# A change to a kernel

A Trainium2 kernel in raw Bass. Each change is traced through the code before it is run; then its result is given, and at the end why.

## The inputs

From the reference program:

~~~python
kernel_name = 'mk_conv_seq_d1_conv_nhwc768_a02469'
_drawn_inputs = setup_inputs
def setup_inputs(seed: int = 0):
    np.random.seed(seed)
    _w = jnp.asarray
    def _rec_inputs():
        import jax
        import jax.numpy as jnp
        _gk = jax.random.key(seed)
        x = -4.65e-05 + 0.9999 * jax.random.normal(jax.random.fold_in(_gk, 1), (4, 128, 128, 768), jnp.float32)
        return x
    x = _rec_inputs()
    def _L0_conv_setup():
        import jax, jax.numpy as jnp
        import numpy as np
        NUM_HEADS = 8
        HIDDEN_SIZE = 768
        BLOCK = HIDDEN_SIZE // NUM_HEADS
        FACTOR = 1
        LAMBDA = 0.01
        FRACTION = 1.0
        SCALE = 0.02
        def softshrink(x, lambd):
            return jnp.where(x > lambd, x - lambd, jnp.where(x < -lambd, x + lambd, jnp.zeros_like(x)))
        key = jax.random.key(seed)
        k = jax.random.split(key, 5)
        B, H, W = (4, 128, 128)
        x = jax.random.normal(k[0], (B, H, W, HIDDEN_SIZE), dtype=jnp.float32)
        w1 = SCALE * jax.random.normal(k[1], (2, NUM_HEADS, BLOCK, BLOCK * FACTOR), dtype=jnp.float32)
        b1 = SCALE * jax.random.normal(k[2], (2, NUM_HEADS, BLOCK * FACTOR), dtype=jnp.float32)
        w2 = SCALE * jax.random.normal(k[3], (2, NUM_HEADS, BLOCK * FACTOR, BLOCK), dtype=jnp.float32)
        b2 = SCALE * jax.random.normal(k[4], (2, NUM_HEADS, BLOCK), dtype=jnp.float32)
        return {'x': x, 'w1': w1, 'b1': b1, 'w2': w2, 'b2': b2}
    _L0_conv_all = _L0_conv_setup()
    _L0_conv_in = {k: v for k, v in _L0_conv_all.items() if k in ('w1', 'b1', 'w2', 'b2', )}
    del _L0_conv_all
    return {
        "x": x,
        "L0_conv_w1": _L0_conv_in["w1"],
        "L0_conv_b1": _L0_conv_in["b1"],
        "L0_conv_w2": _L0_conv_in["w2"],
        "L0_conv_b2": _L0_conv_in["b2"],
    }
def setup_inputs(seed=0):
    import zlib
    import numpy as np
    out = dict(_drawn_inputs(seed))
    spreads = {}
    factors = {'L0_conv_b1': 200.0, 'L0_conv_b2': 200.0}
    for name, (base, spread) in spreads.items():
        noise = np.random.default_rng([zlib.crc32(name.encode()), seed]).standard_normal(out[name].shape)
        drawn = base * np.exp(spread * noise) if base else spread * noise
        out[name] = jnp.asarray(drawn.astype(out[name].dtype))
    for name, factor in factors.items():
        out[name] = (out[name] * factor).astype(out[name].dtype)
    return out
~~~

## The kernel

This version passes the check below.

~~~python
import concourse.bass as bass
from concourse import mybir
from contextlib import ExitStack
def fourier_mixer_kernel(nc, x, w1, b1, w2, b2, f_x, g_h_high, g_h_rest, g_w, mirror, turn,
                         chunk_of_slot, diagonal, out):
    F32, F32R, F16, BF16 = mybir.dt.float32, mybir.dt.float32r, mybir.dt.float16, mybir.dt.bfloat16
    I32 = mybir.dt.int32
    ALU = mybir.AluOpType
    ACT = mybir.ActivationFunctionType
    AX = mybir.AxisListType
    IMAGES, H, W, CHANNELS = x.shape
    HEADS, C = w1.shape[1], w1.shape[2]
    P = 128
    assert H == W == P
    HALF = P // 2
    LAMBDA = 0.01
    LEAST = 1e-30
    NCOS, NSIN = HALF + 1, HALF - 1
    GC = 4
    GROUPS = C // GC
    A_BANKS = 4
    CK = 4
    CHUNKS = [[0, HALF]] + [list(range(k, min(k + CK, HALF))) for k in range(1, HALF, CK)]
    NCH = len(CHUNKS)
    DK = 2
    MERGED = 1
    BANKS_OF = [[(0, 0, DK)]]
    for ks in CHUNKS[1:]:
        BANKS_OF.append([(1 + sum(map(len, BANKS_OF)) + i, k, min(DK, len(ks) - k))
                         for i, k in enumerate(range(0, len(ks), DK))])
    NB = 1 + sum(map(len, BANKS_OF))
    assert NB % 2 == 0
    NS = NCH
    SHARED_EXPONENT = 14
    EXPONENT_MASK = 0x7F800000
    SCALE_BITS = (2 * 127 + SHARED_EXPONENT) << 23
    E_BANKS = 4
    LOADS = 4
    HL = H // LOADS
    PAIRS = HEADS // 2
    with ExitStack() as ctx:
        def sb(name, shape, dt=F32):
            return ctx.enter_context(nc.sbuf_tensor(name, shape, dt))
        def sem(name):
            return ctx.enter_context(nc.semaphore(name))
        tile = [sb(f"tile{s}", [P, H, C]) for s in range(2)]
        spec = sb("spec", [P, P + HALF, C])
        zs = sb("zs", [P, 1 + 2 * CK * C])
        real_zs = sb("real_zs", [P, 1 + 2 * 2 * C])
        real_z = real_zs[:, 1:].rearrange("p (r k c) -> p r k c", r=2, c=C)
        xs_u = sb("xs_u", [P, 2, CK * P])
        xs = xs_u[0:C, :, :].rearrange("c r (k m) -> c r k m", m=P)
        high = [sb(f"high{i}", [P, 2, CK * P], F32R) for i in range(2)]
        rest = [sb(f"rest{i}", [P, 2, CK * P], F32R) for i in range(2)]
        o_r = [sb(f"o_r{i}", [C + 1, CK, P]) for i in range(2)]
        o_u = [sb(f"o_u{i}", [P, CK * P]) for i in range(2)]
        o_i = [o[0:C, :].rearrange("c (k m) -> c k m", m=P) for o in o_u]
        us = [o_u[0][:, :], o_u[1][:, :], xs_u[:, 0, :], xs_u[:, 1, :]]
        us = [v.rearrange("p (c h) -> p c h", c=GC) for v in us]
        w1t = xs_u[0:C, 0, 0:2 * C].rearrange("c (r o) -> c r o", r=2)
        w1_high = sb("w1_high", [C, 3, C], F32R)
        w1_rest = sb("w1_rest", [C, 3, C], F32R)
        w2t = sb("w2t", [C + 1, 3, C])
        b1t = sb("b1t", [C, 2])
        fx = sb("fx", [P, P])
        gh_high = sb("gh_high", [P, P], F16)
        gh_rest = sb("gh_rest", [P, P], F16)
        gw = real_zs[:, 1:1 + P]
        gw_high = sb("gw_high", [P, P], F32R)
        gw_rest = sb("gw_rest", [P, P], F32R)
        mir = sb("mir", [P, 2, P])
        single = sb("single", [P, 10])
        low = single[:, 0:1]
        one = single[:, 1:2]
        started = single[:, 3:5]
        back = single[:, 5:6]
        sgn = single[:, 6:8]
        turned = single[:, 8:10]
        scales = sb("scales", [P, 4, NS])
        largest = scales[:, 0, :]
        top = scales[:, 1, :]
        power = scales[:, 2, :]
        scale = scales[:, 3, :]
        own = sb("own", [NS, NS], BF16)
        pick = sb("pick", [NS, P], BF16)
        diag = sb("diag", [NS, NS])
        psum = ctx.enter_context(nc.psum_tensor("banks", [P, 8, 512], F32))
        b_bank = [psum[:, i, :] for i in range(4)]
        c_bank = [psum[:, 4 + i, :] for i in range(2)]
        d_bank = [psum[:, 6 + i, :] for i in range(2)]
        e_bank = b_bank
        slot_scales = c_bank[0][:, 0:NS]
        consts_in = sem("consts_in")
        set_once = sem("set_once")
        x_loaded = [sem(f"x_loaded{s}") for s in range(2)]
        x_stored = [sem(f"x_stored{s}") for s in range(2)]
        w1_loaded = sem("w1_loaded")
        w2_loaded = sem("w2_loaded")
        w_high = sem("w_high")
        w_ready = sem("w_ready")
        g_high = sem("g_high")
        g_ready = sem("g_ready")
        a_done = sem("a_done")
        y_ready = sem("y_ready")
        b_done = sem("b_done")
        b_copied = sem("b_copied")
        combined = sem("combined")
        x_high = sem("x_high")
        x_ready = sem("x_ready")
        c_done = sem("c_done")
        o_ready = sem("o_ready")
        d_done = sem("d_done")
        above_ready = sem("above_ready")
        z_ready = sem("z_ready")
        turned_real = sem("turned_real")
        largest_ready = sem("largest_ready")
        top_ready = sem("top_ready")
        power_ready = sem("power_ready")
        scale_ready = sem("scale_ready")
        z_high = sem("z_high")
        z_split = sem("z_split")
        z_doubled = sem("z_doubled")
        own_ready = sem("own_ready")
        picked = sem("picked")
        back_ready = sem("back_ready")
        turned_ready = sem("turned_ready")
        e_done = sem("e_done")
        e_copied = sem("e_copied")
        combined_u = sem("combined_u")
        u_high = sem("u_high")
        u_ready = sem("u_ready")
        f_done = sem("f_done")
        added = sem("added")
        x_v = x.rearrange("b h w (g s c) -> b g s w h c", s=2, c=C)
        out_v = out.rearrange("b h w (g s c) -> b g s w h c", s=2, c=C)
        w1_v = w1.rearrange("r (g s) i o -> g s i r o", s=2)
        b1_v = b1.rearrange("r (g s) o -> g s o r", s=2)
        w2_v = w2.rearrange("r (g s) i o -> g s r i o", s=2)
        b2_v = b2.rearrange("r (g s) (a o) -> g s a r o", s=2, a=1)
        W2_DMAS = 4
        CONSTANTS = 8
        def parts(j, m):
            return d_bank[j % 2][:, 0:2 * m * C].rearrange("p (r c) -> p r c", r=2)
        def z_place(k, k0, m):
            if k == 0:
                return real_z.rearrange("p r k c -> p r (k c)")
            all_of = zs[:, 1:1 + 2 * len(CHUNKS[k]) * C].rearrange("p (r c) -> p r c", r=2)
            return all_of[:, :, k0 * C:(k0 + m) * C]
        def unscaled(i):
            m = len(CHUNKS[i]) if i else 1
            row = (zs if i else real_zs)[:, 0:1 + 2 * m * C]
            return row[:, 1:].rearrange("p (r c) -> p r c", r=2), row
        z_parts = spec[:, :, :].bitcast(F16).rearrange("p k (q c) -> p k q c", q=2)
        def z_slots(i, part):
            ky, m = (CHUNKS[i][0], len(CHUNKS[i])) if i else (0, 1)
            return z_parts[:, 0:P, part, :].rearrange("p (r k) c -> p r k c", r=2)[:, :, ky:ky + m, :]
        block = ctx.enter_context(nc.Block())
        @block.sync
        def _(sp):
            for dst, src in ((fx[:], f_x), (gh_high[:], g_h_high), (gh_rest[:], g_h_rest),
                             (gw, g_w), (mir[:], mirror), (sgn, turn), (pick[:], chunk_of_slot),
                             (diag[:], diagonal)):
                sp.dma_start(dst, src).then_inc(consts_in, 16)
            with sp.Fori(0, IMAGES) as b:
                with sp.Fori(0, PAIRS) as g:
                    t = b * PAIRS + g
                    for s in range(2):
                        n = t * 2 + s
                        sp.wait_ge(x_stored[s], t * (16 * LOADS) + 1)
                        for q in range(LOADS):
                            sp.dma_start(tile[s][:, q * HL:(q + 1) * HL, :],
                                         x_v[b, g, s, :, q * HL:(q + 1) * HL, :]).then_inc(x_loaded[s], 16)
                        sp.wait_ge(added, n * GROUPS + 1)
                        sp.dma_start(w1t, w1_v[g, s]).then_inc(w1_loaded, 16)
                        sp.dma_start(b1t[:], b1_v[g, s], allow_slow_non_contiguous=True).then_inc(w2_loaded, 16)
                        for r in range(2):
                            sp.dma_start(w2t[0:C, 1 + r, :], w2_v[g, s, r]).then_inc(w2_loaded, 16)
                        sp.dma_start(w2t[C:C + 1, 1:3, :], b2_v[g, s]).then_inc(w2_loaded, 16)
        @block.gpsimd
        def _(pool):
            nc.gpsimd.memset(low, -LAMBDA)
            nc.gpsimd.memset(one, 1.0)
            nc.gpsimd.memset(zs[:, 0:1], LEAST)
            nc.gpsimd.memset(real_zs[:, 0:1], LEAST).then_inc(set_once, 1)
            pool.wait_ge(set_once, 1)
            def double_z(n, i):
                pool.wait_ge(z_split, n * NS + (i + 1))
                nc.gpsimd.tensor_tensor(largest[:, i:i + 1], one, one, ALU.mult)
                ky, m = (CHUNKS[i][0], len(CHUNKS[i])) if i else (0, 1)
                nc.gpsimd.tensor_copy(spec[:, P + ky:P + ky + m, :],
                                      spec[:, ky:ky + m, :]).then_inc(z_doubled, 1)
            def find_top(n, i):
                pool.wait_ge(largest_ready, n * NS + (i + 1))
                nc.gpsimd.tensor_tensor(scale[:, i:i + 1], one, one, ALU.mult)
                nc.gpsimd.partition_all_reduce(top[:, i:i + 1], largest[:, i:i + 1], P,
                                               bass.bass_isa.ReduceOp.max).then_inc(top_ready, 1)
            def rest_u(n, g):
                q = g % E_BANKS
                pool.wait_ge(u_high, n * GROUPS + (g + 1))
                nc.gpsimd.tensor_tensor(rest[q % 2][:, q // 2, :], us[q].rearrange("p c h -> p (c h)"),
                                        high[q % 2][:, q // 2, :].bitcast(F32),
                                        ALU.subtract).then_inc(u_ready, 1)
            with pool.Fori(0, IMAGES * PAIRS) as t:
                for s in range(2):
                    n = t * 2 + s
                    find_top(n, 0)
                    find_top(n, 1)
                    for i in range(2, NS):
                        if i == 2:
                            double_z(n, 0)
                        double_z(n, i - 1)
                        find_top(n, i)
                    double_z(n, NS - 1)
                    for g in range(GROUPS):
                        rest_u(n, g)
        @block.tensor
        def _(pe):
            def stage_a(n, s):
                for g in range(GROUPS):
                    if g >= A_BANKS:
                        pe.wait_ge(y_ready, n * GROUPS + (g - A_BANKS + 1))
                    for c in range(GC):
                        last = nc.tensor.matmul(b_bank[g % A_BANKS][:, c * P:(c + 1) * P],
                                                tile[s][:, :, g * GC + c], fx[:], start=True, stop=True)
                    last.then_inc(a_done, 1)
            def stage_b(n, s, k):
                if k == 0:
                    pe.wait_ge(y_ready, (n + 1) * GROUPS)
                if k >= 2:
                    pe.wait_ge(combined, n * NCH + (k - 1))
                re, im = b_bank[2 * (k % 2)], b_bank[2 * (k % 2) + 1]
                for i, ky in enumerate(CHUNKS[k]):
                    last = nc.tensor.matmul(re[0:C, i * P:(i + 1) * P], spec[:, ky, :], fx[:],
                                            start=True, stop=True)
                    if k:
                        last = nc.tensor.matmul(im[0:C, i * P:(i + 1) * P], spec[:, HALF + ky, :], fx[:],
                                                start=True, stop=True)
                last.then_inc(b_done, 1)
            def stage_c(n, s, k):
                pe.wait_ge(x_ready, n * NCH + (k + 1))
                if k:
                    pe.wait_ge(o_ready, n * NCH + k)
                m = len(CHUNKS[k])
                hi, lo = high[k % 2][0:C, :, 0:m * P], rest[k % 2][0:C, :, 0:m * P]
                for o, mats in zip(c_bank, ((0, 2), (1, 0))):
                    terms = [(w, v[:, part, :]) for part, j in enumerate(mats) for w, v in
                             ((w1_high[:, j, :], hi), (w1_high[:, j, :], lo), (w1_rest[:, j, :], hi))]
                    for q, (w, v) in enumerate(terms):
                        last = nc.tensor.matmul(o[0:C, 0:m * P], w, v, start=q == 0, stop=q == len(terms) - 1)
                last.then_inc(c_done, 1)
            def stage_d(n, s, k):
                pe.wait_ge(o_ready, n * NCH + (k + 1))
                for j, k0, m in BANKS_OF[k]:
                    if j >= 2:
                        pe.wait_ge(z_ready, n * NB + (j - 1))
                    else:
                        pe.wait_ge(added, n * GROUPS + 1)
                    o = d_bank[j % 2][:, 0:2 * m * C].rearrange("p (r k c) -> p k r c", r=2, c=C)
                    for i in range(m):
                        nc.tensor.matmul(o[:, i], o_r[k % 2][:, k0 + i, :], w2t[:, 1:3, :], start=True, stop=False)
                        last = nc.tensor.matmul(o[:, i], o_i[k % 2][:, k0 + i, :], w2t[0:C, 0:2, :],
                                                start=False, stop=True)
                    last.then_inc(d_done, 1)
            def merge_real(n):
                pe.wait_ge(turned_real, n + 1)
                o = d_bank[MERGED % 2]
                pe.wait_ge(added, n * GROUPS + 1)
                even, odd = mir[:, 0, :], mir[:, 1, :]
                nc.tensor.matmul(o[:, 0:C], even, real_z[:, 0, 0, :], start=True, stop=False)
                nc.tensor.matmul(o[:, 0:C], odd, real_z[:, 1, 1, :], start=False, stop=True)
                nc.tensor.matmul(o[:, C:2 * C], even, real_z[:, 0, 1, :], start=True, stop=False)
                nc.tensor.matmul(o[:, C:2 * C], odd, real_z[:, 1, 0, :], start=False,
                                 stop=True).then_inc(d_done, 1)
            def spread_scales(n):
                pe.wait_ge(own_ready, n + 1)
                nc.tensor.matmul(slot_scales, pick[:], own[:], start=True, stop=True).then_inc(picked, 1)
            def stage_e(n, g):
                if g == 0:
                    pe.wait_ge(z_split, (n + 1) * NS)
                    pe.wait_ge(z_doubled, (n + 1) * NS)
                if g >= E_BANKS:
                    pe.wait_ge(combined_u, n * GROUPS + (g - E_BANKS + 1))
                o = e_bank[g % E_BANKS].rearrange("p (c h) -> p c h", c=GC)
                for c in range(GC):
                    for slots, cols in ((slice(0, P), slice(0, NCOS)), (slice(HALF, None), slice(NCOS, P))):
                        hi, lo = (z_parts[:, slots, part, g * GC + c] for part in range(2))
                        nc.tensor.matmul(o[:, c, cols], hi, gh_high[:, cols], start=True, stop=False)
                        nc.tensor.matmul(o[:, c, cols], hi, gh_rest[:, cols], start=False, stop=False)
                        last = nc.tensor.matmul(o[:, c, cols], lo, gh_high[:, cols], start=False, stop=True)
                last.then_inc(e_done, 1)
            def stage_f(n, g):
                pe.wait_ge(u_ready, n * GROUPS + (g + 1))
                if g >= 2:
                    pe.wait_ge(added, n * GROUPS + g)
                q = g % E_BANKS
                hi, lo = high[q % 2][:, q // 2, :], rest[q % 2][:, q // 2, :]
                nc.tensor.matmul(d_bank[g % 2], gw_high[:], hi, start=True, stop=False)
                nc.tensor.matmul(d_bank[g % 2], gw_high[:], lo, start=False, stop=False)
                nc.tensor.matmul(d_bank[g % 2], gw_rest[:], hi, start=False, stop=True).then_inc(f_done, 1)
            pe.wait_ge(consts_in, 16 * CONSTANTS)
            pe.wait_ge(g_ready, 1)
            pe.wait_ge(added, 1)
            with pe.Fori(0, IMAGES * PAIRS) as t:
                for s in range(2):
                    n = t * 2 + s
                    pe.wait_ge(x_loaded[s], (t + 1) * (16 * LOADS))
                    stage_a(n, s)
                    pe.wait_ge(w_ready, n + 2)
                    for k in range(-2, NCH):
                        if k + 2 < NCH:
                            stage_b(n, s, k + 2)
                        if 0 <= k + 1 < NCH:
                            stage_c(n, s, k + 1)
                        if k == 1:
                            merge_real(n)
                        if k >= 0:
                            stage_d(n, s, k)
                    spread_scales(n)
                    for g in range(-E_BANKS, GROUPS):
                        if g >= 0:
                            stage_f(n, g)
                        if g + E_BANKS < GROUPS:
                            stage_e(n, g + E_BANKS)
        @block.scalar
        def _(act):
            def copy_y(n, g):
                act.wait_ge(a_done, n * GROUPS + (g + 1))
                nc.scalar.activation(spec[:, 0:P, g * GC:(g + 1) * GC].rearrange("p k c -> p c k"),
                                     b_bank[g % A_BANKS][:, :].rearrange("p (c k) -> p c k", c=GC),
                                     ACT.Copy).then_inc(y_ready, 1)
            def copy_b(n, k):
                act.wait_ge(b_done, n * NCH + (k + 1))
                m = len(CHUNKS[k])
                sums = psum[0:C, 2 * (k % 2):2 * (k % 2) + 2, 0:m * P].rearrange("c r (k m) -> c r k m", k=m)
                if k:
                    act.wait_ge(x_ready, n * NCH + k)
                    nc.scalar.activation(xs[:, :, 0:m, 0:NCOS], sums[:, :, :, 0:NCOS],
                                         ACT.Copy).then_inc(b_copied, 1)
                else:
                    nc.scalar.activation(xs[:, 0, 0:m, 0:NCOS], sums[:, 0, :, 0:NCOS], ACT.Copy)
                    nc.scalar.activation(xs[:, 0, 0:m, NCOS:P], sums[:, 0, :, 1:HALF], ACT.Copy)
                    nc.scalar.activation(xs[:, 1, 0:m, 1:HALF], sums[:, 0, :, NCOS:P],
                                         ACT.Copy).then_inc(b_copied, 1)
            def split_x(n, k):
                act.wait_ge(combined, n * NCH + (k + 1))
                m = len(CHUNKS[k])
                nc.scalar.activation(high[k % 2][0:C, :, 0:m * P],
                                     xs[:, :, 0:m, :].rearrange("c r k m -> c r (k m)"),
                                     ACT.Copy).then_inc(x_high, 1)
            def relu(n, s, k):
                act.wait_ge(c_done, n * NCH + (k + 1))
                m = len(CHUNKS[k])
                for j, o in enumerate((o_r, o_i)):
                    last = nc.scalar.activation(o[k % 2][0:C, 0:m, :], c_bank[j][0:C, 0:m * P], ACT.Relu,
                                                bias=b1t[:, j:j + 1])
                last.then_inc(o_ready, 1)
            def shrink_above(n, k):
                if k >= 2:
                    act.wait_ge(z_split, n * NS + k)
                for j, k0, m in BANKS_OF[k]:
                    act.wait_ge(d_done, n * NB + (j + 1))
                    nc.scalar.activation(z_place(k, k0, m), parts(j, m), ACT.Relu,
                                         bias=low).then_inc(above_ready, 1)
            def split_z(n, i):
                act.wait_ge(scale_ready, n * NS + (i + 1))
                values, _ = unscaled(i)
                nc.scalar.activation(z_slots(i, 0), values.rearrange("p r (k c) -> p r k c", c=C), ACT.Copy,
                                     scale=scale[:, i:i + 1]).then_inc(z_high, 1)
            def copy_e(n, g):
                act.wait_ge(e_done, n * GROUPS + (g + 1))
                q = g % E_BANKS
                if g >= E_BANKS:
                    act.wait_ge(u_ready, n * GROUPS + (g - E_BANKS + 1))
                nc.scalar.activation(us[q][:, :, 0:NCOS],
                                     e_bank[q].rearrange("p (c h) -> p c h", c=GC)[:, :, 0:NCOS], ACT.Copy,
                                     scale=back).then_inc(e_copied, 1)
            def split_u(n, g):
                act.wait_ge(combined_u, n * GROUPS + (g + 1))
                q = g % E_BANKS
                if g >= E_BANKS:
                    act.wait_ge(f_done, n * GROUPS + (g - E_BANKS + 1))
                nc.scalar.activation(high[q % 2][:, q // 2, :], us[q].rearrange("p c h -> p (c h)"),
                                     ACT.Copy).then_inc(u_high, 1)
            act.wait_ge(set_once, 1)
            with act.Fori(0, IMAGES) as b:
                with act.Fori(0, PAIRS) as p:
                    t = b * PAIRS + p
                    for s in range(2):
                        n = t * 2 + s
                        for g in range(GROUPS):
                            copy_y(n, g)
                        act.wait_ge(w2_loaded, (n + 1) * (16 * W2_DMAS))
                        for k in range(-2, NCH):
                            if k + 2 < NCH:
                                copy_b(n, k + 2)
                            if k == 2:
                                split_z(n, 0)
                            if k >= 2:
                                split_z(n, k - 1)
                            if k + 2 < NCH:
                                split_x(n, k + 2)
                            if 0 <= k + 1 < NCH:
                                relu(n, s, k + 1)
                            if k >= 0:
                                shrink_above(n, k)
                        split_z(n, NS - 1)
                        act.wait_ge(back_ready, n + 1)
                        for g in range(GROUPS + 1):
                            if g < GROUPS:
                                copy_e(n, g)
                            if g:
                                split_u(n, g - 1)
                        act.wait_ge(added, (n + 1) * GROUPS + 1)
                        for q in range(LOADS):
                            act.dma_start(out_v[b, p, s, :, q * HL:(q + 1) * HL, :],
                                          tile[s][:, q * HL:(q + 1) * HL, :]).then_inc(x_stored[s], 16)
            for s in range(2):
                act.wait_ge(x_stored[s], 16 * LOADS * IMAGES * PAIRS + 1)
        @block.vector
        def _(dve):
            def split_w(n):
                dve.wait_ge(w1_loaded, (n + 1) * 16)
                nc.vector.tensor_copy(w1_high[:, 0:2, :], w1t[:])
                nc.vector.tensor_scalar(w1_high[:, 2, :], w1t[:, 1, :], -1.0, None, ALU.mult).then_inc(w_high, 1)
                dve.wait_ge(w_high, n + 1)
                nc.vector.tensor_tensor(w1_rest[:, 0:2, :], w1t[:], w1_high[:, 0:2, :].bitcast(F32), ALU.subtract)
                nc.vector.scalar_tensor_tensor(w1_rest[:, 2, :], w1t[:, 1, :], -1.0,
                                               w1_high[:, 2, :].bitcast(F32), ALU.mult, ALU.subtract)
                dve.wait_ge(w2_loaded, (n + 1) * (16 * W2_DMAS))
                nc.vector.tensor_scalar(w2t[0:C, 0, :], w2t[0:C, 2, :], -1.0, None, ALU.mult).then_inc(w_ready, 1)
            def sums_of(k, part):
                m = len(CHUNKS[k])
                other = b_bank[2 * (k % 2) + (1 - part if k else 0)][0:C, 0:m * P]
                return xs[:, part, 0:m, :], other.rearrange("c (k m) -> c k m", k=m)[:, :, NCOS:P]
            def combine_negative(n, k):
                dve.wait_ge(b_copied, n * NCH + (k + 1))
                (r, from_im), (i, from_re) = sums_of(k, 0), sums_of(k, 1)
                if k == 0:
                    nc.vector.memset(i[:, :, 0:NCOS:HALF], 0.0)
                    nc.vector.tensor_scalar(i[:, :, NCOS:P], from_re, -1.0, None, ALU.mult).then_inc(combined, 1)
                    return
                nc.vector.tensor_tensor(r[:, :, NCOS:P], r[:, :, 1:HALF], from_im, ALU.add)
                nc.vector.tensor_tensor(i[:, :, NCOS:P], i[:, :, 1:HALF], from_re, ALU.subtract)
            def combine_positive_real(n, k):
                r, from_im = sums_of(k, 0)
                nc.vector.tensor_tensor(r[:, :, 1:HALF], r[:, :, 1:HALF], from_im, ALU.subtract)
            def combine_positive_imag(n, k):
                i, from_re = sums_of(k, 1)
                nc.vector.tensor_tensor(i[:, :, 1:HALF], i[:, :, 1:HALF], from_re, ALU.add).then_inc(combined, 1)
            def rest_x(n, k):
                dve.wait_ge(x_high, n * NCH + (k + 1))
                m = len(CHUNKS[k])
                nc.vector.tensor_tensor(rest[k % 2][0:C, :, 0:m * P],
                                        xs[:, :, 0:m, :].rearrange("c r k m -> c r (k m)"),
                                        high[k % 2][0:C, :, 0:m * P].bitcast(F32),
                                        ALU.subtract).then_inc(x_ready, 1)
            def shrink(n, k):
                for j, k0, m in BANKS_OF[k]:
                    dve.wait_ge(above_ready, n * (NB - 1) + (j + 1 if j == 0 else j))
                    dst = z_place(k, k0, m)
                    nc.vector.scalar_tensor_tensor(dst, parts(j, m), LAMBDA, dst, ALU.add,
                                                   ALU.min).then_inc(z_ready, 1)
            def turn_real(n):
                dve.wait_ge(z_ready, n * NB + 1)
                nc.vector.tensor_scalar(real_z[:, 1, 1, :], real_z[:, 1, 1, :], -1.0, None,
                                        ALU.mult).then_inc(turned_real, 1)
            def copy_merged(n):
                dve.wait_ge(d_done, n * NB + (MERGED + 1))
                values, _ = unscaled(0)
                nc.vector.tensor_copy(values, parts(MERGED, 1)).then_inc(z_ready, 1)
            def find_largest(n, i):
                dve.wait_ge(z_ready, n * NB + (BANKS_OF[i][-1][0] + 1 if i else MERGED + 1))
                _, row = unscaled(i)
                nc.vector.tensor_reduce(largest[:, i:i + 1], row, AX.X, ALU.max,
                                        apply_absolute_value=True).then_inc(largest_ready, 1)
            def find_power(n, i):
                dve.wait_ge(top_ready, n * NS + (i + 1))
                nc.vector.tensor_scalar(power[:, i:i + 1].bitcast(I32), top[:, i:i + 1].bitcast(I32),
                                        EXPONENT_MASK, None, ALU.bitwise_and).then_inc(power_ready, 1)
            def find_scale(n, i):
                dve.wait_ge(power_ready, n * NS + (i + 1))
                nc.vector.tensor_scalar(scale[:, i:i + 1].bitcast(I32), power[:, i:i + 1].bitcast(I32),
                                        -1, SCALE_BITS, ALU.mult, ALU.add).then_inc(scale_ready, 1)
            def rest_z(n, i):
                dve.wait_ge(z_high, n * NS + (i + 1))
                values, _ = unscaled(i)
                hi, lo = z_slots(i, 0), z_slots(i, 1)
                for part in range(2):
                    last = nc.vector.scalar_tensor_tensor(
                        lo[:, part], values[:, part, :].rearrange("p (k c) -> p k c", c=C), scale[:, i:i + 1],
                        hi[:, part], ALU.mult, ALU.subtract)
                last.then_inc(z_split, 1)
            def scales_by_slot(n):
                nc.vector.tensor_tensor(own[:], power[0:NS, :], diag[:], ALU.mult).then_inc(own_ready, 1)
            def take_scales(n):
                dve.wait_ge(picked, n + 1)
                nc.vector.tensor_reduce(back, slot_scales, AX.X, ALU.add).then_inc(back_ready, 1)
                dve.wait_ge(back_ready, n + 1)
                nc.vector.tensor_scalar(turned, sgn, back, None, ALU.mult).then_inc(turned_ready, 1)
                dve.wait_ge(turned_ready, n + 1)
            def combine_u(n, g):
                dve.wait_ge(e_copied, n * GROUPS + (g + 1))
                o = us[g % E_BANKS]
                sin = e_bank[g % E_BANKS].rearrange("p (c h) -> p c h", c=GC)[:, :, NCOS:P]
                nc.vector.scalar_tensor_tensor(o[:, :, P - 1:HALF:-1], sin, turned[:, 1:2], o[:, :, 1:HALF],
                                               ALU.mult, ALU.add)
                nc.vector.scalar_tensor_tensor(o[:, :, 1:HALF], sin, turned[:, 0:1], o[:, :, 1:HALF],
                                               ALU.mult, ALU.add).then_inc(combined_u, 1)
            def add_x(n, s, g):
                dve.wait_ge(f_done, n * GROUPS + (g + 1))
                dst = tile[s][:, :, g * GC:(g + 1) * GC].rearrange("p h c -> p c h")
                nc.vector.tensor_tensor(dst, dst, d_bank[g % 2].rearrange("p (c h) -> p c h", c=GC),
                                        ALU.add).then_inc(added, 1)
            for i in range(2):
                nc.vector.memset(o_r[i][C:C + 1, :, :], 1.0).then_inc(x_stored[i], 1)
            nc.vector.memset(started[:, 0:1], 0.0).then_inc(added, 1)
            nc.vector.memset(started[:, 1:2], 0.0).then_inc(w_ready, 1)
            dve.wait_ge(consts_in, 16 * CONSTANTS)
            nc.vector.tensor_copy(gw_high[:], gw).then_inc(g_high, 1)
            dve.wait_ge(g_high, 1)
            nc.vector.tensor_tensor(gw_rest[:], gw, gw_high[:].bitcast(F32), ALU.subtract).then_inc(g_ready, 1)
            with dve.Fori(0, IMAGES * PAIRS) as t:
                for s in range(2):
                    n = t * 2 + s
                    split_w(n)
                    for k in range(-2, NCH):
                        if k + 2 < NCH:
                            combine_negative(n, k + 2)
                        if k == 2:
                            find_power(n, 0)
                        if k >= 2:
                            find_power(n, k - 1)
                        if 0 < k + 2 < NCH:
                            combine_positive_real(n, k + 2)
                        if k == 2:
                            find_scale(n, 0)
                        if k >= 2:
                            find_scale(n, k - 1)
                        if 0 < k + 2 < NCH:
                            combine_positive_imag(n, k + 2)
                        if k == 2:
                            rest_z(n, 0)
                        if k >= 2:
                            rest_z(n, k - 1)
                        if k + 2 < NCH:
                            rest_x(n, k + 2)
                        if k == 1:
                            copy_merged(n)
                            find_largest(n, 0)
                        if k >= 0:
                            shrink(n, k)
                        if k == 0:
                            turn_real(n)
                        if k >= 1:
                            find_largest(n, k)
                    find_power(n, NS - 1)
                    find_scale(n, NS - 1)
                    scales_by_slot(n)
                    rest_z(n, NS - 1)
                    take_scales(n)
                    for g in range(GROUPS + E_BANKS - 1):
                        if g < GROUPS:
                            combine_u(n, g)
                        if g >= E_BANKS - 1:
                            add_x(n, s, g - E_BANKS + 1)
_INS = ["x", "L0_conv_w1", "L0_conv_b1", "L0_conv_w2", "L0_conv_b2"]
def _tables(p):
    import ml_dtypes
    import numpy as np
    half = p // 2
    angle = 2 * np.pi * (np.outer(np.arange(p), np.arange(half + 1)) % p) / p
    cos, sin = np.cos(angle), np.sin(angle)
    kx = np.concatenate([np.arange(half + 1), -np.arange(1, half)])
    f_x = np.concatenate([cos[:, :half + 1], -sin[:, 1:half]], 1)
    back = 2 * np.pi * (np.outer(kx, np.arange(half + 1)) % p) / p
    g_h = np.concatenate([np.cos(back), np.sin(back)[:, 1:half]], 1)
    g_h_high = g_h.astype(np.float16)
    g_h_rest = (g_h - g_h_high).astype(np.float16)
    g_w = 2 * f_x.T / p ** 2
    g_w[0] /= 2
    g_w[half] /= 2
    partner = np.array([list(kx % p).index((-k) % p) for k in kx])
    same, swap = np.eye(p), np.eye(p)[partner]
    even, odd = (same + swap) / 2, (same - swap) / 2
    mirror = np.stack([even, odd.T], 1)
    turn = np.ones((p, 2))
    turn[:half, 0] = -1
    turn[half:, 1] = -1
    group = np.array([(k % half + 3) // 4 for k in range(p)])
    chunk_of_slot = (group[None, :] == np.arange(half // 4 + 1)[:, None])
    diagonal = np.eye(half // 4 + 1) * 2.0 ** -14
    out = {k: np.ascontiguousarray(v, np.float32) for k, v in
           dict(f_x=f_x, g_h_high=g_h_high, g_h_rest=g_h_rest, g_w=g_w, mirror=mirror, turn=turn,
                chunk_of_slot=chunk_of_slot, diagonal=diagonal).items()}
    out["g_h_high"], out["g_h_rest"] = g_h_high, g_h_rest
    out["chunk_of_slot"] = chunk_of_slot.astype(ml_dtypes.bfloat16)
    return out
def kernel(**inputs):
    import numpy as _np
    import concourse.bacc as _bacc
    from concourse import mybir as _mybir
    from concourse.bass_utils import run_bass_kernel_spmd as _run
    nc = _bacc.Bacc("TRN2", target_bir_lowering=False, num_devices=1)
    arrays, args = {}, []
    for name in _INS:
        arrays[f"in_{name}_dram"] = _np.ascontiguousarray(inputs[name])
    for name, a in _tables(128).items():
        arrays[f"const_{name}_dram"] = a
    for name, a in arrays.items():
        args.append(nc.dram_tensor(name, a.shape, _mybir.dt.from_np(a.dtype), kind="ExternalInput").ap())
    shape = inputs["x"].shape
    args.append(nc.dram_tensor("out_0_dram", shape, _mybir.dt.float32, kind="ExternalOutput").ap())
    fourier_mixer_kernel(nc, *args)
    r = _run(nc, [arrays], core_ids=[0])
    return r.results[0]["out_0_dram"]
~~~

## The check

Each version is built for the chip and then run in the instruction-level simulator with its race detector on. The run must end, and the outputs must be finite and agree with the reference within bounds. A version can fail by a data race, a semaphore race, a deadlock, NaN or inf, wrong values, a read of memory that it has not written, or a refusal by the build. The simulator fills memory that was never written with NaN and refuses most reads of bytes that still belong to an earlier tile.

## Change 1, to the kernel above

~~~diff
--- before.py
+++ after.py
@@ -31,6 +31,7 @@
     NB = 1 + sum(map(len, BANKS_OF))
     assert NB % 2 == 0
     NS = NCH
+    LATE = NCH - 2
     SHARED_EXPONENT = 14
     EXPONENT_MASK = 0x7F800000
     SCALE_BITS = (2 * 127 + SHARED_EXPONENT) << 23
@@ -49,6 +50,7 @@
         real_zs = sb("real_zs", [P, 1 + 2 * 2 * C])
         real_z = real_zs[:, 1:].rearrange("p (r k c) -> p r k c", r=2, c=C)
         xs_u = sb("xs_u", [P, 2, CK * P])
+        late_zs = xs_u[:, :, :].rearrange("p r k -> p (r k)")
         xs = xs_u[0:C, :, :].rearrange("c r (k m) -> c r k m", m=P)
         high = [sb(f"high{i}", [P, 2, CK * P], F32R) for i in range(2)]
         rest = [sb(f"rest{i}", [P, 2, CK * P], F32R) for i in range(2)]
@@ -57,7 +59,7 @@
         o_i = [o[0:C, :].rearrange("c (k m) -> c k m", m=P) for o in o_u]
         us = [o_u[0][:, :], o_u[1][:, :], xs_u[:, 0, :], xs_u[:, 1, :]]
         us = [v.rearrange("p (c h) -> p c h", c=GC) for v in us]
-        w1t = xs_u[0:C, 0, 0:2 * C].rearrange("c (r o) -> c r o", r=2)
+        w1t = real_zs[0:C, 1:1 + 2 * C].rearrange("c (r o) -> c r o", r=2)
         w1_high = sb("w1_high", [C, 3, C], F32R)
         w1_rest = sb("w1_rest", [C, 3, C], F32R)
         w2t = sb("w2t", [C + 1, 3, C])
@@ -83,6 +85,7 @@
         scale = scales[:, 3, :]
         own = sb("own", [NS, NS], BF16)
         pick = sb("pick", [NS, P], BF16)
+        picks = real_zs[0:NS, 1 + P:1 + 2 * P]
         diag = sb("diag", [NS, NS])
         psum = ctx.enter_context(nc.psum_tensor("banks", [P, 8, 512], F32))
         b_bank = [psum[:, i, :] for i in range(4)]
@@ -120,6 +123,7 @@
         z_high = sem("z_high")
         z_split = sem("z_split")
         z_doubled = sem("z_doubled")
+        last_doubled = sem("last_doubled")
         own_ready = sem("own_ready")
         picked = sem("picked")
         back_ready = sem("back_ready")
@@ -144,21 +148,23 @@
         def z_place(k, k0, m):
             if k == 0:
                 return real_z.rearrange("p r k c -> p r (k c)")
-            all_of = zs[:, 1:1 + 2 * len(CHUNKS[k]) * C].rearrange("p (r c) -> p r c", r=2)
-            return all_of[:, :, k0 * C:(k0 + m) * C]
+            return unscaled(k)[0][:, :, k0 * C:(k0 + m) * C]
         def unscaled(i):
             m = len(CHUNKS[i]) if i else 1
-            row = (zs if i else real_zs)[:, 0:1 + 2 * m * C]
+            row = (late_zs if i == NCH - 2 else zs if i else real_zs)[:, 0:1 + 2 * m * C]
             return row[:, 1:].rearrange("p (r c) -> p r c", r=2), row
         z_parts = spec[:, :, :].bitcast(F16).rearrange("p k (q c) -> p k q c", q=2)
         def z_slots(i, part):
             ky, m = (CHUNKS[i][0], len(CHUNKS[i])) if i else (0, 1)
             return z_parts[:, 0:P, part, :].rearrange("p (r k) c -> p r k c", r=2)[:, :, ky:ky + m, :]
+        def doubled(i):
+            ky, m = (CHUNKS[i][0], len(CHUNKS[i])) if i else (0, 1)
+            return z_parts[:, P + ky:P + ky + m, :, :], z_parts[:, ky:ky + m, :, :]
         block = ctx.enter_context(nc.Block())
         @block.sync
         def _(sp):
             for dst, src in ((fx[:], f_x), (gh_high[:], g_h_high), (gh_rest[:], g_h_rest),
-                             (gw, g_w), (mir[:], mirror), (sgn, turn), (pick[:], chunk_of_slot),
+                             (gw, g_w), (mir[:], mirror), (sgn, turn), (picks, chunk_of_slot),
                              (diag[:], diagonal)):
                 sp.dma_start(dst, src).then_inc(consts_in, 16)
             with sp.Fori(0, IMAGES) as b:
@@ -170,7 +176,7 @@
                         for q in range(LOADS):
                             sp.dma_start(tile[s][:, q * HL:(q + 1) * HL, :],
                                          x_v[b, g, s, :, q * HL:(q + 1) * HL, :]).then_inc(x_loaded[s], 16)
-                        sp.wait_ge(added, n * GROUPS + 1)
+                        sp.wait_ge(turned_ready, n + 1)
                         sp.dma_start(w1t, w1_v[g, s]).then_inc(w1_loaded, 16)
                         sp.dma_start(b1t[:], b1_v[g, s], allow_slow_non_contiguous=True).then_inc(w2_loaded, 16)
                         for r in range(2):
@@ -186,9 +192,7 @@
             def double_z(n, i):
                 pool.wait_ge(z_split, n * NS + (i + 1))
                 nc.gpsimd.tensor_tensor(largest[:, i:i + 1], one, one, ALU.mult)
-                ky, m = (CHUNKS[i][0], len(CHUNKS[i])) if i else (0, 1)
-                nc.gpsimd.tensor_copy(spec[:, P + ky:P + ky + m, :],
-                                      spec[:, ky:ky + m, :]).then_inc(z_doubled, 1)
+                nc.gpsimd.tensor_copy(*doubled(i)).then_inc(z_doubled, 1)
             def find_top(n, i):
                 pool.wait_ge(largest_ready, n * NS + (i + 1))
                 nc.gpsimd.tensor_tensor(scale[:, i:i + 1], one, one, ALU.mult)
@@ -208,9 +212,10 @@
                     for i in range(2, NS):
                         if i == 2:
                             double_z(n, 0)
-                        double_z(n, i - 1)
+                        if i < NS - 1:
+                            double_z(n, i - 1)
                         find_top(n, i)
-                    double_z(n, NS - 1)
+                    double_z(n, NS - 2)
                     for g in range(GROUPS):
                         rest_u(n, g)
         @block.tensor
@@ -277,12 +282,14 @@
             def stage_e(n, g):
                 if g == 0:
                     pe.wait_ge(z_split, (n + 1) * NS)
-                    pe.wait_ge(z_doubled, (n + 1) * NS)
                 if g >= E_BANKS:
                     pe.wait_ge(combined_u, n * GROUPS + (g - E_BANKS + 1))
                 o = e_bank[g % E_BANKS].rearrange("p (c h) -> p c h", c=GC)
-                for c in range(GC):
-                    for slots, cols in ((slice(0, P), slice(0, NCOS)), (slice(HALF, None), slice(NCOS, P))):
+                for slots, cols in ((slice(0, P), slice(0, NCOS)), (slice(HALF, None), slice(NCOS, P))):
+                    if g == 0 and cols.start:
+                        pe.wait_ge(z_doubled, (n + 1) * (NS - 1))
+                        pe.wait_ge(last_doubled, n + 1)
+                    for c in range(GC):
                         hi, lo = (z_parts[:, slots, part, g * GC + c] for part in range(2))
                         nc.tensor.matmul(o[:, c, cols], hi, gh_high[:, cols], start=True, stop=False)
                         nc.tensor.matmul(o[:, c, cols], hi, gh_rest[:, cols], start=False, stop=False)
@@ -355,8 +362,10 @@
                                                 bias=b1t[:, j:j + 1])
                 last.then_inc(o_ready, 1)
             def shrink_above(n, k):
-                if k >= 2:
-                    act.wait_ge(z_split, n * NS + k)
+                if k >= 2 and k != NCH - 2:
+                    act.wait_ge(z_split, n * NS + (k if k < NCH - 1 else k - 1))
+                if k == NCH - 2:
+                    act.wait_ge(x_ready, (n + 1) * NCH)
                 for j, k0, m in BANKS_OF[k]:
                     act.wait_ge(d_done, n * NB + (j + 1))
                     nc.scalar.activation(z_place(k, k0, m), parts(j, m), ACT.Relu,
@@ -393,16 +402,20 @@
                         for k in range(-2, NCH):
                             if k + 2 < NCH:
                                 copy_b(n, k + 2)
+                            elif k + 1 < NCH:
+                                relu(n, s, k + 1)
                             if k == 2:
                                 split_z(n, 0)
-                            if k >= 2:
+                            if 2 <= k < LATE:
                                 split_z(n, k - 1)
                             if k + 2 < NCH:
                                 split_x(n, k + 2)
-                            if 0 <= k + 1 < NCH:
-                                relu(n, s, k + 1)
+                                if k + 1 >= 0:
+                                    relu(n, s, k + 1)
                             if k >= 0:
                                 shrink_above(n, k)
+                            if k >= LATE:
+                                split_z(n, k - 1)
                         split_z(n, NS - 1)
                         act.wait_ge(back_ready, n + 1)
                         for g in range(GROUPS + 1):
@@ -455,6 +468,8 @@
                                         high[k % 2][0:C, :, 0:m * P].bitcast(F32),
                                         ALU.subtract).then_inc(x_ready, 1)
             def shrink(n, k):
+                if k == NCH - 2:
+                    nc.vector.memset(late_zs[:, 0:1], LEAST)
                 for j, k0, m in BANKS_OF[k]:
                     dve.wait_ge(above_ready, n * (NB - 1) + (j + 1 if j == 0 else j))
                     dst = z_place(k, k0, m)
@@ -497,7 +512,7 @@
                 nc.vector.tensor_reduce(back, slot_scales, AX.X, ALU.add).then_inc(back_ready, 1)
                 dve.wait_ge(back_ready, n + 1)
                 nc.vector.tensor_scalar(turned, sgn, back, None, ALU.mult).then_inc(turned_ready, 1)
-                dve.wait_ge(turned_ready, n + 1)
+                dve.wait_ge(turned_ready, n + 2)
             def combine_u(n, g):
                 dve.wait_ge(e_copied, n * GROUPS + (g + 1))
                 o = us[g % E_BANKS]
@@ -516,9 +531,12 @@
             nc.vector.memset(started[:, 0:1], 0.0).then_inc(added, 1)
             nc.vector.memset(started[:, 1:2], 0.0).then_inc(w_ready, 1)
             dve.wait_ge(consts_in, 16 * CONSTANTS)
+            nc.vector.tensor_copy(pick[:], picks)
             nc.vector.tensor_copy(gw_high[:], gw).then_inc(g_high, 1)
             dve.wait_ge(g_high, 1)
             nc.vector.tensor_tensor(gw_rest[:], gw, gw_high[:].bitcast(F32), ALU.subtract).then_inc(g_ready, 1)
+            dve.wait_ge(g_ready, 1)
+            nc.vector.memset(turned, 0.0).then_inc(turned_ready, 1)
             with dve.Fori(0, IMAGES * PAIRS) as t:
                 for s in range(2):
                     n = t * 2 + s
@@ -528,19 +546,19 @@
                             combine_negative(n, k + 2)
                         if k == 2:
                             find_power(n, 0)
-                        if k >= 2:
+                        if 2 <= k < NCH - 1:
                             find_power(n, k - 1)
                         if 0 < k + 2 < NCH:
                             combine_positive_real(n, k + 2)
                         if k == 2:
                             find_scale(n, 0)
-                        if k >= 2:
+                        if 2 <= k < NCH - 1:
                             find_scale(n, k - 1)
                         if 0 < k + 2 < NCH:
                             combine_positive_imag(n, k + 2)
                         if k == 2:
                             rest_z(n, 0)
-                        if k >= 2:
+                        if 2 <= k < LATE:
                             rest_z(n, k - 1)
                         if k + 2 < NCH:
                             rest_x(n, k + 2)
@@ -551,12 +569,18 @@
                             shrink(n, k)
                         if k == 0:
                             turn_real(n)
+                        if k == LATE:
+                            rest_z(n, k - 1)
                         if k >= 1:
                             find_largest(n, k)
-                    find_power(n, NS - 1)
-                    find_scale(n, NS - 1)
+                    for i in (NS - 2, NS - 1):
+                        find_power(n, i)
+                        find_scale(n, i)
                     scales_by_slot(n)
+                    rest_z(n, NS - 2)
                     rest_z(n, NS - 1)
+                    dve.wait_ge(z_split, (n + 1) * NS)
+                    nc.vector.tensor_copy(*doubled(NS - 1)).then_inc(last_doubled, 1)
                     take_scales(n)
                     for g in range(GROUPS + E_BANKS - 1):
                         if g < GROUPS:
@@ -565,7 +589,6 @@
                             add_x(n, s, g - E_BANKS + 1)
 _INS = ["x", "L0_conv_w1", "L0_conv_b1", "L0_conv_w2", "L0_conv_b2"]
 def _tables(p):
-    import ml_dtypes
     import numpy as np
     half = p // 2
     angle = 2 * np.pi * (np.outer(np.arange(p), np.arange(half + 1)) % p) / p
@@ -593,7 +616,6 @@
            dict(f_x=f_x, g_h_high=g_h_high, g_h_rest=g_h_rest, g_w=g_w, mirror=mirror, turn=turn,
                 chunk_of_slot=chunk_of_slot, diagonal=diagonal).items()}
     out["g_h_high"], out["g_h_rest"] = g_h_high, g_h_rest
-    out["chunk_of_slot"] = chunk_of_slot.astype(ml_dtypes.bfloat16)
     return out
 def kernel(**inputs):
     import numpy as _np
~~~

### Trace

1. Hunks in order.
- `LATE = NCH - 2`: a constant.
- `late_zs`: a view of all of `xs_u`.
- `w1t` moves from `xs_u` to `real_zs[0:C, 1:193]`.
- `picks`: fp32 staging in `real_zs[0:NS, 129:257]`.
- New semaphore `last_doubled`.
- `z_place`/`unscaled`: chunk `NCH - 2` goes to `late_zs`. `doubled(i)` gives fp16 views of the doubled slots.
- sync: the mask DMA lands in `picks`; the weight loads wait on `turned_ready` instead of `added`.
- gpsimd: `double_z` uses `doubled`; the last chunk is dropped there.
- tensor: `stage_e` puts the column half outermost and waits for the doubles only before the second half.
- scalar: new waits in `shrink_above`; `relu` and `split_z` move.
- vector: a memset of `late_zs`, a `turned_ready` count raised by one, a prologue copy, reordered power/scale/rest, and the last doubling.
- Tables: `chunk_of_slot` stays fp32.

2. Sizes. C=96, HALF=64; the chunks are [0,64], then 1-4 up to 57-60, then 61-63. So NCH=NS=17 and LATE=15. Chunk k≥1 has banks j=2k and 2k+1, and NB=34. Chunk 15 has four members and needs 1+768=769 columns of `xs_u`'s 1024. `real_zs` has 385 columns: `gw` uses 1..128, `picks` 129..256, `w1t` 1..192. No allocation grows.

3. Prologue. Do the bytes of `gw` and `picks` survive until they are read? DVE waits `consts_in` 128 and then copies `pick` and `gw_high`. It computes `gw_rest`, waits `g_ready`, and only then raises `turned_ready` to 1. SP's first `w1t` DMA waits `turned_ready >= 1`, so it follows all those reads. PE reads `pick` after `g_ready`, whose increment comes from a DVE instruction behind the copy. The table is [17,128] fp32 of zeros and ones, exact in bf16, and the DMA performs no cast. The pool's memset touches column 0 only.

4. `w1t` at trip n. SP waits n+1; with the initial increment this is `take_scales(n-1)`. Earlier uses of `real_zs` are the previous `w1t` load (closed by `w1_loaded` in `split_w`), `shrink_above(n-1, 0)` (closed by `above_ready` in `shrink`), `merge_real` (closed by `d_done` in `copy_merged`), `split_z(0)` (closed by `z_high` in `rest_z(0)`), and DVE's own reads and writes. All precede that increment. Can `shrink_above(n, 0)` overwrite `w1t` before `split_w(n)` has read it? It needs `d_done`, hence `stage_d`, which PE issues after `pe.wait_ge(w_ready, n + 2)`. That increment sits on the last instruction of `split_w`. Ordered.

5. `b1t` and `w2t` are also loaded earlier now, during the e/f phase of n-1. `relu(16)` reads `b1t` and raises `o_ready`; `stage_d(16)` waits it and reads `w2t`. `d_done` 34 then gates `shrink_above(16)`, which gates DVE's shrink, power and `turned_ready`. Both readers are finished. `w1_loaded` and `w2_loaded` for n+1 cannot start counting before `turned_ready` of n, by which time DVE and ACT have passed their waits for n.

6. `turned_ready` values: initial 1; n=0 ends at 2 and DVE waits `n + 2` = 2. At the last n=31 it ends at 33 and DVE waits 33. SP's last wait is 32. `combine_u` thus sees the fresh `turned`.

7. `late_zs` against `xs`. The last `xs` work is chunk 16 at k=14: `copy_b`, the combines, `split_x`, `rest_x`. `act.wait_ge(x_ready, (n + 1) * NCH)` gives 17 at n=0, meaning `rest_x(16)` is complete, and it had waited `x_high` for `split_x(16)`. So `shrink_above(15)` writes free bytes. DVE's memset of column 0 comes after `rest_x(16)`, which DVE knows complete through `find_power(14)`'s wait on `top_ready`: `find_top(14)` had waited `largest_ready` from `find_largest(14)`, issued behind `rest_x(16)`. ACT's read of that column ended before `x_high` 17, which DVE awaited.

8. Is the memset visible to `find_largest(15)`? That waits `z_ready` n*34+32, raised by the shrink instructions behind the memset in the in-order engine; an intervening DVE op and a semaphore lie between. The Trainium skill's vector engine page names a semaphore as one cure for a stale same-engine read-after-write, and it is present.

9. `late_zs` against `us[2]` and `us[3]`. `copy_e` writes them after `e_done`, and `stage_e(0)` first waits `z_split` (n+1)*17, which covers `rest_z(15)` and through `z_high` also `split_z(15)`. In the other direction, pool's reads of `us` at n-1 precede `u_ready`, then `stage_f`, then the later `b_done` that gates `copy_b(n, 0)`.

10. `zs` reuse. Chunk 16 follows chunk 14 in `zs`. `shrink_above(16)` waits `z_split` n*17+15, meaning `rest_z(0..14)`. `find_largest(14)` is earlier on DVE. Chunks 2 to 14 keep the wait k.

11. Cycles at the tail, k=14: DVE does `rest_z(13)`, `rest_x(16)`, `shrink(14)`, `find_largest(14)`. Pool does `double_z(13)`, `find_top(14)`. DVE at k=15 runs `find_power(14)` and `find_scale(14)`, then `shrink(15)`. ACT at k=15 runs `relu(16)`, needing `c_done` 17. PE's `stage_c(16)` needs `x_ready` 17 and `o_ready` 16 and follows `stage_d(14)`, which needs `z_ready` 28 (chunk 13). All are available. ACT then does `shrink_above(15)` and `split_z(14)`; DVE does `shrink(15)`, `rest_z(14)`, `find_largest(15)`.

12. k=16: ACT's `shrink_above(16)` has z_split 15. PE's `stage_d(16)` has `o_ready` 17 and chunk 15's `z_ready`. DVE does `shrink(16)`, `find_largest(16)`. Pool: `double_z(14)`, `find_top(15)`, `find_top(16)`, then `double_z(15)`. DVE gets `top_ready` 16 and 17 without needing chunk 15's double. ACT's `split_z(15)` and `split_z(16)` get scale 16 and 17. `rest_z(15)` and `rest_z(16)` follow. No cycle appears.

13. Order and counts. `z_high`, `scale_ready`, `z_split` and `largest_ready` are each raised for 0 to 16 in sequence: `split_z` gives 0 at k=2, 1..13 for k=2..14, 14 and 15 at k=15,16, and 16 after. `rest_z` gives 0..13, 14 at LATE, then 15, 16. Powers: 0..14 in the loop, then 15, 16.

14. Doubles. Pool does 0 to 15, that is 16 per n, and PE waits `(n + 1) * (NS - 1)`. DVE waits the full `z_split`, copies slots 61..63 to 189..191, and raises `last_doubled`. Previous PE reads of those slots precede the `f_done` that DVE consumed in `add_x`. The fp16 views address the same bytes as before, and SBUF fp16 is legal on both engines.

15. `stage_e` order. Each column range gets three consecutive matmuls, start first. The PSUM page says `start` clears bits over the whole bank for the quadrants; every group is closed before the next starts, so no open partial sum is lost. The first half reads slots 0..127, covered by `z_split`. `cols.start` is 0, then 65, so the extra waits come once. `last_doubled` precedes `take_scales` on DVE, and `spread_scales` precedes `stage_e` on PE, so neither blocks the other.

16. `scales_by_slot` now precedes `rest_z(15)`. It reads all powers; `find_scale(16)` had waited `power_ready` 17. PE writes `slot_scales` in `c_bank[0]` after `stage_d(16)` awaited the last relu, so that bank has no other user.

17. Dummy writes. Pool's write of `largest[:, 15]` in `double_z(15)` is before `z_doubled`, which PE awaits ahead of the next trip. `scale[:, i]` is overwritten by pool only after `largest_ready`, while `find_scale` waits through `top_ready`. Nothing is left open.

18. Weighing. The riskiest new access is `late_zs` over `xs_u`, closed by `act.wait_ge(x_ready, (n + 1) * NCH)` and later by `z_split` before `stage_e`. Next is `w1t` in `real_zs`, closed by `turned_ready`. No fault was found; the forecast is a pass.

Verdict before the run: it passes the check (chance of passing: 88 in 100).

### Result

The version passed the check.

## Why change 1 passed

A near version failed with a data race:

~~~text
RaceCondition: Single-core race (core 0)
WRITE(real_zs) without proper synchronization with prior op READ(real_zs) which is DVE instruction #7, but this WRITE is only synchronized with DVE instructions through #4. The current op is SDMA packets on HWDGE queue of SP (qSPDynamicHW) engines 0,1,2,3,4,5,6,7,8,9,10,11,12,13,14,15 (#12 on engine 0).
Prior Instruction I-5073 : DVE TensorTensor wait:S[g_high]>=1 out=[dt.float32r@gw_rest_set:[[128, 128], [1, 128]]] in=[dt.float32@real_zs_set+1:[[385, 128], [1, 128]], dt.float32@gw_high_set:[[128, 128], [1, 128]]] op=AluOpType.subtract  update:S[g_ready]++1
[cut]
~~~

From that version to this one (the hunks that bear on the fault; 17 others are left out):

~~~diff
--- before.py
+++ after.py
@@ -84,4 +86,5 @@
         own = sb("own", [NS, NS], BF16)
         pick = sb("pick", [NS, P], BF16)
+        picks = real_zs[0:NS, 1 + P:1 + 2 * P]
         diag = sb("diag", [NS, NS])
         psum = ctx.enter_context(nc.psum_tensor("banks", [P, 8, 512], F32))
@@ -155,9 +158,12 @@
             ky, m = (CHUNKS[i][0], len(CHUNKS[i])) if i else (0, 1)
             return z_parts[:, 0:P, part, :].rearrange("p (r k) c -> p r k c", r=2)[:, :, ky:ky + m, :]
+        def doubled(i):
+            ky, m = (CHUNKS[i][0], len(CHUNKS[i])) if i else (0, 1)
+            return z_parts[:, P + ky:P + ky + m, :, :], z_parts[:, ky:ky + m, :, :]
         block = ctx.enter_context(nc.Block())
         @block.sync
         def _(sp):
             for dst, src in ((fx[:], f_x), (gh_high[:], g_h_high), (gh_rest[:], g_h_rest),
-                             (gw, g_w), (mir[:], mirror), (sgn, turn), (pick[:], chunk_of_slot),
+                             (gw, g_w), (mir[:], mirror), (sgn, turn), (picks, chunk_of_slot),
                              (diag[:], diagonal)):
                 sp.dma_start(dst, src).then_inc(consts_in, 16)
@@ -518,10 +530,12 @@
                 nc.vector.memset(o_r[i][C:C + 1, :, :], 1.0).then_inc(x_stored[i], 1)
             nc.vector.memset(started[:, 0:1], 0.0).then_inc(added, 1)
-            nc.vector.memset(turned, 0.0).then_inc(turned_ready, 1)
             nc.vector.memset(started[:, 1:2], 0.0).then_inc(w_ready, 1)
             dve.wait_ge(consts_in, 16 * CONSTANTS)
+            nc.vector.tensor_copy(pick[:], picks)
             nc.vector.tensor_copy(gw_high[:], gw).then_inc(g_high, 1)
             dve.wait_ge(g_high, 1)
             nc.vector.tensor_tensor(gw_rest[:], gw, gw_high[:].bitcast(F32), ALU.subtract).then_inc(g_ready, 1)
+            dve.wait_ge(g_ready, 1)
+            nc.vector.memset(turned, 0.0).then_inc(turned_ready, 1)
             with dve.Fori(0, IMAGES * PAIRS) as t:
                 for s in range(2):
~~~

The riskiest spot is the prologue. `w1t` now lies in `real_zs[0:C, 1:1 + 2 * C]`, over `gw` and part of `picks`, and SP loads it after only `sp.wait_ge(turned_ready, n + 1)`, which is 1 on the first trip. Here the increment to 1 follows `dve.wait_ge(g_ready, 1)`, so the copies to `pick` and `gw_high` and the subtract into `gw_rest` are finished before the DMA may write.

In the near version `nc.vector.memset(turned, 0.0).then_inc(turned_ready, 1)` stood before the constants wait. It was the fourth DVE instruction, after three memsets. The message says the SP write is synchronized through #4 only, while the conflicting read is #7, the TensorTensor that reads `real_zs` and raises `g_ready`. The count agrees: fifth memset, `gw_high` copy, subtract. The deciding rule is in the message and the code: a semaphore orders only what precedes its increment.

In the other new sharing, `late_zs` over `xs_u`, ACT's overwrite is ordered by `act.wait_ge(x_ready, (n + 1) * NCH)`, which the `c_done` wait of `relu(16)` already implies. That puts the overwrite behind `rest_x(16)`, the last reader. A version without that wait was not run.

The trace in hindsight. The forecast was right. Step 3 decided it: it placed the first increment of `turned_ready` behind the reads of `gw` and `picks`, exactly what the near version lacked. Recounted: 17 chunks, 34 banks, 769 of 1024 columns, 32 trips, 16 Pool doublings per trip, `z_split` 15 before chunk 16; all stand. Step 18 ranked `late_zs` above `w1t`, though the near run failed on `w1t`. The pass settles the tail's order against deadlock in the simulator; chip behaviour was not run.

To carry over. When a DMA destination moves onto a buffer that also stages constants, check that the first increment its wait accepts comes after every prologue read of those bytes has completed, not merely from the same engine.
